# A change to a kernel

A Trainium2 kernel in raw Bass. Each change is traced through the code before it is run; then its result is given, and at the end why.

## The inputs

From the reference program:

~~~python
kernel_name = 'mk_gnn_ffn_d1_gnn_r32_7e50d7'
~~~

The reference program's inputs, by name, type and shape:

~~~text
x: float32 [3125, 256]
src: int32 [50000]
dst: int32 [50000]
L0_gnn_conv_weight: float32 [256, 256]
L0_gnn_conv_bias: float32 [256]
L0_gnn_self_weight: float32 [256, 256]
L0_gnn_bias: float32 [256]
L0_gnn_gamma: float32 [256]
L0_gnn_beta: float32 [256]
L0_ffn_gate_w: float32 [256, 8]
L0_ffn_gate_b: float32 [8]
L0_ffn_w1: float32 [8, 256, 1024]
L0_ffn_b1: float32 [8, 1024]
L0_ffn_w2: float32 [8, 1024, 256]
L0_ffn_b2: float32 [8, 256]
~~~

## The kernel

This version passes the check below. Parts that the changes do not touch are left out, as marked.

~~~python
from contextlib import ExitStack
from math import ceil
import concourse.bass as bass
from concourse import mybir
ALU = mybir.AluOpType
ACT = mybir.ActivationFunctionType
AX_X = mybir.AxisListType.X
F32 = mybir.dt.float32
F32R = mybir.dt.float32r
BF16 = mybir.dt.bfloat16
I32 = mybir.dt.int32
NT = 25
XG = 5
CN = 5
WIDE = 7
SEG = 4
AB = 4
HB = 4
EPS = 1e-5
ROUND = 12582912.0
PACK = 4096
NOWHERE = 1.0e6
FLT_MAX = 3.4028234663852886e38
CAPACITY_FACTOR = 1.25
INFINITE = 1.0e4
LAST_BANKS = (0, 1, 6, 7)
DIRECT = 15
OLD_HIGH = {15: [0], 16: [1], 17: [2], 24: [3]}
OLD_LOW = {17: [0], 18: [1], 19: [2], 24: [3]}
ONEHOTS = {15: (0, 0), 16: (0, 1), 20: (1, 0), 22: (1, 1)}
def gnn_then_moe(nc, x, src, dst, conv_w, conv_b, self_w, self_b, gamma, beta,
                 gate_w, gate_b, w1, b1, w2, b2, out):
    N, D = x.shape
    E = src.shape[0]
    NX, _, F = w1.shape
    NP = N // NT
    NCH = E // NP
    KD = D // 128
    KF = F // 128
    CAP = max(1, ceil(CAPACITY_FACTOR * N / NX))
    SLOTS = 512
    SP4 = ceil(CAP / 4)
    SC = 4 * SP4
    ROW = D + 4 + NX + D
    TOK, MEAN, RSTD, LGT, ROWX = 0, 1, 2, 4, 4 + NX
    SENT = ROWX + D
    GRP = 100
    ROWE = E // GRP
    BLK = 250
    NB = ROWE // BLK
    HALVES = ((0, KD * F), (KD * F, KD * F + KF * D))
    PAIRS = tuple((t, min(t + 2, NT)) for t in range(0, NT, 2))
    NU = len(PAIRS)
    GROUP_PAIRS = ((0, 1), (1, 3), (3, 5), (5, 7), (7, 9), (9, 11), (11, 13))
    ROUTES = tuple((PAIRS[a][0], PAIRS[z - 1][1]) for a, z in GROUP_PAIRS)
    BY_POOL = NT - 2
    TX = NT // XG
    CHUNKS = N // CN
    CPT = NP // CN
    CG = CHUNKS // NP
    SPAN = 128
    MIDR = NP // 2
    MIDW = CN // 2
    TOP = PACK - 1
    SEGS = ceil(CPT / SEG)
    LN2 = NP + 1
    WIDE_FROM = 6
    SHIFT_AT = 3
    LAG = 3
    NSPLIT, SSPLIT = 112, 112
    LO_AT = 32
# ... lines 72 to 75 left out
    def high_count(t):
        return high_order.index(t) + 1
    def low_count(t):
        return low_order.index(t) + 1
    def xw_bank(t):
        return (2, 3)[t % 2] if t <= DIRECT else (5, 4, 2, 3)[(t - DIRECT - 1) % 4]
# ... lines 82 to 84 left out
    table = nc.dram_tensor("message_table", (N, D), F32).ap()
    keys = nc.dram_tensor("edge_keys", (E,), F32).ap()
    slots = nc.dram_tensor("dispatched_rows", (NX * SLOTS, SENT), F32).ap()
    with ExitStack() as ctx:
        def sb(name, shape, dt=F32):
            return ctx.enter_context(nc.sbuf_tensor(name, shape, dt))
        def sem(name):
            return ctx.enter_context(nc.semaphore(name))
        FB = 4
# ... lines 94 to 99 left out
            def __init__(self, first, last):
                names = list(sizes)
                self.at = arena_at + sum(sizes[k] for k in names[:names.index(first)])
                self.end = arena_at + sum(sizes[k] for k in names[:names.index(last) + 1])
            def place(self, name, shape, dt=F32):
                size = 2 if dt == BF16 else 4
                for n in shape[1:]:
                    size *= n
                t = nc.alloc_sbuf_tensor_at(name, shape, dt, offset=self.at)
                self.at += ceil(size / 32) * 32
                assert self.at <= self.end, name
                return t
        XY = Part("xy", "xy").place("XY", [NP, NT, ROW])
        Y = XY[:, :, 0:D]
        X = XY[:, :, ROW - D:ROW]
        sent = XY[:, :, ROW - SENT:ROW]
        Z = Part("z", "z").place("Z", [NP, NT, D])
        YS = Part("y", "y").place("YS", [NP, NT, 2, D], F32R)
        p = Part("a", "a")
        A = [p.place(f"A{b}", [NP, NT, NP], F32R) for b in range(2)]
        p = Part("oh", "oh")
        OHR = [p.place(f"OHR{b}", [128, CPT, LN2], BF16) for b in range(2)]
        OHV = [p.place(f"OHV{b}", [128, CPT, LN2], BF16) for b in range(2)]
        last_dev = Part("oh", "oh").place("last_dev", [NP, NT - BY_POOL, 2, D])
        def dev_of(t):
            return dev[:, t % 2] if t < BY_POOL else last_dev[:, t - BY_POOL]
# ... lines 126 to 143 left out
        OHW = p.place("OHW", [128, CHUNKS, CN], BF16)
# ... lines 145 to 191 left out
        G = p.place("G", [SP4, 3, 4, SENT])
# ... lines 193 to 197 left out
        def w1_of(a):
            return a[:, 0:KD * F].rearrange("p (k f) -> p k f", k=KD)
        def w2_of(a):
            return a[:, KD * F:].rearrange("p (k d) -> p k d", k=KF)
        empty = sb("empty", [SP4, 1, SENT])
        ident = sb("ident", [128, 128])
        ident_bf = sb("ident_bf", [128, 128], BF16)
        ones = sb("ones", [NP, NP])
        ones_bf = sb("ones_bf", [128, NP], BF16)
        upper = sb("upper", [NP, NP], BF16)
        lane = sb("lane", [NP, NP])
        lane_r = sb("lane_r", [128, LN2], BF16)
        lane_v = sb("lane_v", [128, LN2], BF16)
        base = sb("base", [NP, CG])
        pack_base = sb("pack_base", [NP, CG])
        minus_top = sb("minus_top", [GRP, 1])
        tile0 = sb("tile0", [NP, NT])
        tokid = sb("tokid", [NP, NT])
        rank = sb("rank", [NP, NT, NX])
        eps = sb("eps", [128, 1])
        wg = sb("wg", [128, KD, NX])
        rows = sb("rows", [NP, 2, D])
        b1r = sb("b1r", [NX * KF + 2 * KD, 128])
        b1c = sb("b1c", [128, NX * KF + 2 * KD])
        bn = sb("bn", [128, 8, KD])
        b2x = sb("b2x", [LO_AT + NX, D], F32R)
        share = sb("share", [128, 128])
        gate_row = sb("gate_row", [NP, 1, NX])
        pick_b2 = sb("pick_b2", [LO_AT + NX, NX], F32R)
        within = sb("within", [NP, CG])
        first = sb("first", [NP, CG])
        first_i = sb("first_i", [NP, CG], I32)
        rT2 = sb("rT2", [128, CHUNKS, 2], BF16)
        vT2 = sb("vT2", [128, CHUNKS, 2], BF16)
        found = sb("found", [NP, 1])
        flag = sb("flag", [1, 1], I32)
        stats = sb("stats", [NP, NT, 6])
        mv = sb("mv", [NP, NT, 2])
        std = sb("std", [NP, NT])
        rstd = sb("rstd", [NP, NT])
        nmr = sb("nmr", [NP, NT])
        rstd1 = sb("rstd1", [NP, NT])
        sqdeg = sb("sqdeg", [NP, NT])
        sqdeg2 = sb("sqdeg2", [NP, NT])
        dinv = sb("dinv", [NP, NT])
        shift = sb("shift", [NP, D])
        bias = sb("bias", [NP, D])
        slot_i = sb("slot_i", [NP, NT], I32)
        tok_i = sb("tok_i", [SP4, 2, 4], I32)
        PS = ctx.enter_context(nc.psum_tensor("PS", [128, 8, 512], F32))
        H_BANKS = (0, 1)
        V_BANK, W_BANK, R_BANK, G_BANK = 4, 5, 6, 7
        P_BANKS = (4, 5)
        ZT_BANKS, X2_BANK, H2_BANK, LG_BANKS, CT_BANKS, S_BANK = (0, 1), 2, 3, (4, 5), (6, 7), 6
        W_AT, RV_AT, DEG_AT, BUILD_AT = 6, 9, 14, 17
        ROOTS = {2: 2, 9: 3, 14: 4}
        consts, ident_ready, search_consts = (sem(s) for s in ("consts", "ident_ready", "search_consts"))
        x_ld = [sem(f"x_ld{g}") for g in range(XG)]
        dst_ld, src_ld, wcs_ld, rows_ld, gate_ld, b1_ld, b2_ld = (
            sem(s) for s in ("dst_ld", "src_ld", "wcs_ld", "rows_ld", "gate_ld", "b1_ld", "b2_ld"))
        passed = sem("passed")
        pool_step = sem("pool_step")
        dve_step = sem("dve_step")
        past_ready, in_ready, dst_r_ready, blocks_summed, first_ready = (
            sem(s) for s in ("past_ready", "in_ready", "dst_r_ready", "blocks_summed", "first_ready"))
        key_ready, keys_stored, spans_gathered = (sem(s) for s in ("key_ready", "keys_stored", "spans_gathered"))
        w_split, v_split, w_turned, rv_turned, wT_ready, rT_ready, vT_ready = (
            sem(s) for s in ("w_split", "v_split", "w_turned", "rv_turned", "wT_ready", "rT_ready", "vT_ready"))
        ohw_ready, deg_counted, degsqrt, dinv_ready, nmr0_ready = (
            sem(s) for s in ("ohw_ready", "deg_counted", "degsqrt", "dinv_ready", "nmr0_ready"))
        found_ready, flag_ready = sem("found_ready"), sem("flag_ready")
        wcs_hi_ready, wcs_lo_ready = sem("wcs_hi_ready"), sem("wcs_lo_ready")
        b1_turned, b1_ready = sem("b1_turned"), sem("b1_ready")
        empties_stored = sem("empties_stored")
        var_ready, std_ready, rstd_ready, nmr_ready = (
            sem(s) for s in ("var_ready", "std_ready", "rstd_ready", "nmr_ready"))
        h_ready, xh_ready, h_turned, hT_hi_ready, hT_lo_ready, xw_done, xw_copied = (
            sem(s) for s in ("h_ready", "xh_ready", "h_turned", "hT_hi_ready", "hT_lo_ready", "xw_done", "xw_copied"))
        bias_ready, z_biased = sem("bias_ready"), sem("z_biased")
        y_hi_ready, y_lo_ready = sem("y_hi_ready"), sem("y_lo_ready")
        onehots, a_built, a_copied, own_added, p_done, z_half, z_done = (
            sem(s) for s in ("onehots", "a_built", "a_copied", "own_added", "p_done", "z_half", "z_done"))
        tile_summed, dev_ready, squared, acc_done, sums_done = (
            sem(s) for s in ("tile_summed", "dev_ready", "squared", "acc_done", "sums_done"))
        fx_ld, fx_deg_oh, fx_deg_mm, fx_deg, fx_sq, fx_step, fx_y, fx_stored = (
            sem(s) for s in ("fx_ld", "fx_deg_oh", "fx_deg_mm", "fx_deg", "fx_sq", "fx_step", "fx_y", "fx_stored"))
        fx_staged, fx_located, fx_gathered, fx_onehot, fx_mm, fx_added, fx_acc = (
            sem(s) for s in ("fx_staged", "fx_located", "fx_gathered", "fx_onehot", "fx_mm", "fx_added", "fx_acc"))
        bn_var, bn_std, bn_ready, z_turned, relu_ready, x2_turned, x2_ready = (
            sem(s) for s in ("bn_var", "bn_std", "bn_ready", "z_turned", "relu_ready", "x2_turned", "x2_ready"))
        out_init = sem("out_init")
        gate_centered, var2_ready, std2_ready, rstd2_ready, xT_turned, xT_ready, logits_done = (
            sem(s) for s in ("gate_centered", "var2_ready", "std2_ready", "rstd2_ready", "xT_turned", "xT_ready",
                             "logits_done"))
        picked, carried, counted, slots_ready, scattered = (
            sem(s) for s in ("picked", "carried", "counted", "slots_ready", "scattered"))
        raw_ld = [sem(f"raw_ld{half}") for half in range(2)]
        w_hi_ready, w_lo_ready = sem("w_hi_ready"), sem("w_lo_ready")
        r_ld = [sem(f"r_ld{b}") for b in range(3)]
        rows_normed = sem("rows_normed")
        r_turned, buf_hi_ready, buf_lo_ready, hid_done, hid_relu, hid_hi_ready, hid_lo_ready = (
            sem(s) for s in ("r_turned", "buf_hi_ready", "buf_lo_ready", "hid_done", "hid_relu", "hid_hi_ready",
                             "hid_lo_ready"))
        exped, probs_ready = sem("exped"), sem("probs_ready")
        ffn_done, y_copied, y_ready, finish_step = (
            sem(s) for s in ("ffn_done", "y_copied", "y_ready", "finish_step"))
        b2_zeroed, b2_hi_ready, b2_ready = sem("b2_zeroed"), sem("b2_hi_ready"), sem("b2_ready")
        placed = [sem(f"placed{b}") for b in range(2)]
        NCONST, NSEARCH = 12, 4
        block = ctx.enter_context(nc.Block())
        def one(n):
            return bass.ds(n, 1)
        def hold(eng, s, n):
            eng.wait_ge(s, n)
            eng.sem_inc(passed, 1)
        def past(n):
            return n + CREDIT
        def flat(a):
            return a.rearrange("p a d -> p (a d)")
        def seg_chunks(s):
            return range(s * SEG, min(CPT, (s + 1) * SEG))
        def split(count, at):
            return ((0, at), (at, count))
        def result(e, j):
            if e == NX - 1:
                return PS[0:SP4, LAST_BANKS[j], 0:D]
            return PS[0:SP4, 4 + 2 * (e % 2) + j // 2, j % 2 * D:(j % 2 + 1) * D]
        def count_bank(t, s):
            ring = (6, 7) if t == 0 else (0, 1, 2, 3) if t < WIDE_FROM else (0, 1, 2, 3, 6, 7)
            return ring[(SEGS * t + s) % len(ring)]
        count_banks = [count_bank(t, s) for t in range(NT) for s in range(SEGS)]
        def bank_free(n):
            return max([m + 1 for m in range(n) if count_banks[m] == count_banks[n]], default=0)
        def segments_before(t):
            if t == 0:
                return {8: (0, 1), 12: (2, 3), 16: (4, 5), 20: (6,)}
            if t + 1 < WIDE_FROM:
                return {0: (0, 1), 7: (2, 3), 14: (4, 5), 20: (6,)}
            return {0: (0, 1, 2), 11: (3, 4, 5, 6)}
        assert SEGS == 7
        @block.sync
        def _(sp):
            for c, (v, ready) in enumerate(((dst, dst_ld), (src, src_ld))):
                sp.dma_start(edges[:, c], v.rearrange("(p n) -> p n", p=GRP)).then_inc(ready, 16)
            xt = x.rearrange("(t p) d -> p t d", p=NP)
            def load_x(g):
                for a, z in split(NP, NSPLIT):
                    sp.dma_start(X[a:z, g * TX:(g + 1) * TX, :], xt[a:z, g * TX:(g + 1) * TX, :]).then_inc(x_ld[g], 16)
            for g in range(2):
                load_x(g)
            sp.wait_ge(key_ready, 1)
            sp.dma_start(keys.rearrange("(p n) -> p n", p=GRP), key[:]).then_inc(keys_stored, 16)
            for g in range(2, XG):
                load_x(g)
            for c, v in enumerate((conv_b, self_b)):
                sp.dma_start(rows[:, c], v.rearrange("(a d) -> a d", a=1).to_broadcast([NP, D])).then_inc(rows_ld, 16)
            sp.dma_start(wg[:], gate_w.rearrange("(k p) e -> p k e", p=128)).then_inc(gate_ld, 16)
            sp.dma_start(gate_row[:, 0], gate_b.rearrange("(a e) -> a e", a=1).to_broadcast([NP, NX])).then_inc(gate_ld, 16)
            sp.dma_start(b1r[0:NX * KF], b1.rearrange("e (f p) -> (e f) p", p=128)).then_inc(b1_ld, 16)
            for c, v in enumerate((gamma, beta)):
                at = NX * KF + KD * c
                sp.dma_start(b1r[at:at + KD], v.rearrange("(k p) -> k p", p=128)).then_inc(b1_ld, 16)
            sp.wait_ge(b2_zeroed, 1)
            for a in (0, LO_AT):
                sp.dma_start(b2raw[a:a + NX], b2).then_inc(b2_ld, 16)
            sp.wait_ge(consts, NCONST)
            sp.wait_ge(y_hi_ready, NT)
            for e in range(NX):
                rows_of = slots[e * SLOTS:e * SLOTS + SC, :].rearrange("(p j) c -> p j c", j=4)
                for a, z in split(SP4, SSPLIT):
                    sp.dma_start(rows_of[a:z], empty[a:z].to_broadcast([z - a, 4, SENT])).then_inc(empties_stored, 16)
            def weights(e, first=False):
                sources = (w1[one(e)].rearrange("a (k p) f -> p (a k) f", p=128),
                           w2[one(e)].rearrange("a (k p) d -> p (a k) d", p=128))
                for half, (place, source) in enumerate(zip((w1_of(raw), w2_of(raw)), sources)):
                    if not first:
                        sp.wait_ge(w_hi_ready, 2 * e - 1 + half)
                        sp.wait_ge(w_lo_ready, 2 * e - 1 + half)
                    sp.dma_start(place, source).then_inc(raw_ld[half], 16)
            def load_rows(e):
                rows_of = slots[bass.ds(e * SLOTS, SC), :].rearrange("(p j) c -> p j c", j=4)
                for a, z in split(SP4, SSPLIT):
                    sp.dma_start(G[a:z, e % 3], rows_of[a:z]).then_inc(r_ld[e % 3], 16)
            sp.wait_ge(sums_done, 1)
            weights(0, True)
            ot = out.rearrange("(t p) d -> p t d", p=NP)
            for (a_pair, z_pair), (t0, t1) in zip(GROUP_PAIRS, ROUTES):
                sp.wait_ge(x2_ready, z_pair)
                for a, z in split(NP, NSPLIT):
                    sp.dma_start(ot[a:z, t0:t1, :], X[a:z, t0:t1, :]).then_inc(out_init, 16)
            sp.wait_ge(scattered, 16 * NT)
            load_rows(0)
            weights(1)
            load_rows(1)
            load_rows(2)
            for e in range(2, NX):
# ... lines 394 to 401 left out
        def _(pool):
# ... lines 403 to 411 left out
            pool.memset(empty[:], 0.0).then_inc(pool_step, 1)
            pool.memset(ones[:], 1.0).then_inc(consts, 1)
            pool.memset(eps[:], EPS).then_inc(consts, 1)
            pool.wait_ge(pool_step, 4)
            pool.affine_select(out=ident[:], in_=ident[:], compare_op=ALU.not_equal, fill=1.0, base=0,
                               pattern=[[-1, 128]], channel_multiplier=1).then_inc(ident_ready, 1)
            pool.affine_select(out=ident_bf[:], in_=ident_bf[:], compare_op=ALU.not_equal, fill=1.0, base=0,
                               pattern=[[-1, 128]], channel_multiplier=1).then_inc(ident_ready, 1)
            pool.affine_select(out=upper[:], in_=upper[:], compare_op=ALU.is_ge, fill=0.0, base=0,
                               pattern=[[1, NP]], channel_multiplier=-1).then_inc(consts, 1)
            pool.iota(lane_r[:], [[1, LN2]], base=-MIDR, channel_multiplier=0,
                      allow_small_or_imprecise_dtypes=True).then_inc(consts, 1)
            pool.memset(lane_v[:], 0.0).then_inc(pool_step, 1)
            pool.wait_ge(pool_step, 5)
            pool.iota(lane_v[:, 0:NP], [[WIDE * PACK, NT], [PACK, CN]], base=-MIDW * PACK, channel_multiplier=0,
                      allow_small_or_imprecise_dtypes=True).then_inc(consts, 1)
            pool.iota(lane[:], [[1, NP]], base=0, channel_multiplier=0,
                      allow_small_or_imprecise_dtypes=True).then_inc(consts, 1)
            pool.iota(tile0[:], [[NP, NT]], base=0, channel_multiplier=0,
                      allow_small_or_imprecise_dtypes=True).then_inc(consts, 1)
            pool.iota(tokid[:], [[NP, NT]], base=0, channel_multiplier=1,
                      allow_small_or_imprecise_dtypes=True).then_inc(consts, 1)
            pool.iota(rank[:], [[0, NT], [-SLOTS, NX]], base=NX * SLOTS, channel_multiplier=0,
                      allow_small_or_imprecise_dtypes=True).then_inc(consts, 1)
            pool.memset(empty[:, :, TOK], NOWHERE).then_inc(consts, 1)
            pool.memset(b2raw[:], 0.0).then_inc(b2_zeroed, 1)
            pool.memset(share[:], 1.0 / D).then_inc(consts, 1)
            pool.wait_ge(ident_ready, 1)
            pool.tensor_tensor(pick_b2[:], ident[0:LO_AT + NX, 0:NX], ident[0:LO_AT + NX, LO_AT:LO_AT + NX],
                               ALU.add).then_inc(consts, 1)
            def layernorm(t):
                if t % TX == 0:
                    pool.wait_ge(rstd_ready, t // TX + 1)
                if t >= HB:
                    pool.wait_ge(h_turned, t - HB + 1)
                pool.tensor_scalar(h[:, t % HB], X[:, t, :], mv[:, t, 0:1], rstd[:, t:t + 1],
                                   ALU.subtract, ALU.mult).then_inc(h_ready, 1)
            pool.wait_ge(first_ready, 1)
            pool.wait_ge(keys_stored, 16)
            for g in range(CG):
                pool.indirect_dma_start(
                    out=kg[:, g, :], out_offset=None, in_=keys.rearrange("(a n) -> a n", a=1),
                    in_offset=bass.IndirectOffsetOnAxis(ap=first_i[:, g:g + 1], axis=1)).then_inc(spans_gathered, 16)
            for t in range(TX, NT):
                layernorm(t)
            pool.wait_ge(bias_ready, 1)
            def add_bias(g):
                if g == 0:
                    pool.wait_ge(xw_copied, NT)
                piece = Z[:, g * TX:(g + 1) * TX, :]
                pool.tensor_tensor(piece, piece, bias[:].unsqueeze(1).to_broadcast([NP, TX, D]),
                                   ALU.add).then_inc(z_biased, 1)
            def add_own(t):
                pool.wait_ge(a_copied, SEGS * (t + 1))
                own = A[(t + 1) % 2][:, t, :]
                pool.tensor_tensor(own, own.bitcast(F32), ident[0:NP, 0:NP], ALU.add).then_inc(own_added, 1)
            def accumulate(t):
                pool.wait_ge(squared, t + 1)
                pool.wait_ge(acc_done, t + 1)
                pool.tensor_tensor(acc[:], acc[:], dev[:, t % 2], ALU.add).then_inc(acc_done, 1)
            for t in range(NT):
                add_own(t)
                if t == 0:
                    pool.wait_ge(onehots, 3)
                if t < XG:
                    add_bias(t)
                if t == 0:
                    pool.memset(acc[:], 0.0).then_inc(acc_done, 1)
                if t >= LAG + 1:
                    accumulate(t - LAG - 1)
            for t in range(NT - LAG - 1, BY_POOL):
                accumulate(t)
            pool.wait_ge(flag_ready, 1)
            late = pool.value_load(flag[0:1, 0:1], min_val=0, max_val=E)
            with pool.If(late > 0):
                pool.wait_ge(z_done, NT)
                for c, v in enumerate((dst, src)):
                    pool.dma_start(fx_i[:, c], v.rearrange("(p c) -> p c", p=NP)).then_inc(fx_ld, 16)
                pool.wait_ge(fx_y, 1)
                pool.dma_start(table.rearrange("(t p) d -> p t d", p=NP), Y).then_inc(fx_stored, 16)
                pool.wait_ge(fx_stored, 16)
                with pool.Fori(0, NCH) as c:
                    hold(pool, fx_staged, c + 1)
                    pool.indirect_dma_start(
                        out=fx_G[:], out_offset=None, in_=table,
                        in_offset=bass.IndirectOffsetOnAxis(ap=fx_idx[:, 0:1], axis=0)).then_inc(fx_gathered, 16)
            for n, (t0, t1) in enumerate(ROUTES):
                pool.wait_ge(slots_ready, n + 1)
                for t in range(t0, t1):
                    if t == 0:
                        pool.wait_ge(empties_stored, 32 * NX)
                    pool.indirect_dma_start(
                        out=slots, out_offset=bass.IndirectOffsetOnAxis(ap=slot_i[:, t:t + 1], axis=0),
                        in_=sent[:, t, :], in_offset=None,
                        bounds_check=NX * SLOTS - 1, oob_is_err=False).then_inc(scattered, 16)
            pool.wait_ge(out_init, 32 * len(ROUTES))
            for e in range(NX):
                for j in range(4):
                    pool.wait_ge(y_ready, 4 * e + j + 1)
                    pool.indirect_dma_start(
                        out=out, out_offset=bass.IndirectOffsetOnAxis(ap=tok_i[:, e % 2, j:j + 1], axis=0),
                        in_=yb[:, e % 2, j, :], in_offset=None,
                        bounds_check=N - 1, oob_is_err=False).then_inc(placed[e % 2], 16)
        @block.scalar
        def _(act):
            for k in range(KD):
                act.dma_start(wcs[:, k, 0:D], conv_w[k * 128:(k + 1) * 128, :]).then_inc(wcs_ld, 16)
                act.dma_start(wcs[:, k, D:2 * D], self_w[k * 128:(k + 1) * 128, :]).then_inc(wcs_ld, 16)
            act.wait_ge(search_consts, NSEARCH)
            act.wait_ge(dst_ld, 16)
            act.activation(dst_r[:], edges[:, 0], ACT.Identity, bias=minus_top[:]).then_inc(dst_r_ready, 1)
            act.wait_ge(wcs_ld, 16 * 2 * KD)
            act.activation(wcs_hi[:], wcs[:], ACT.Copy).then_inc(wcs_hi_ready, 1)
            act.wait_ge(consts, NCONST)
            def root(g):
                act.wait_ge(var_ready, g + 1)
                act.activation(std[:, g * TX:(g + 1) * TX], mv[:, g * TX:(g + 1) * TX, 1], ACT.Sqrt,
                               bias=eps[0:NP, 0:1]).then_inc(std_ready, 1)
            def layernorm(t):
                if t >= HB:
                    act.wait_ge(h_turned, t - HB + 1)
                act.activation(h[:, t % HB], X[:, t, :], ACT.Identity, bias=nmr[:, t:t + 1],
                               scale=rstd[:, t:t + 1]).then_inc(h_ready, 1)
            def copy_hT(t):
                act.wait_ge(h_turned, t + 1)
                if t >= 2:
                    act.wait_ge(xw_done, t - 1)
                act.activation(hT_hi[:, t % 2], PS[:, H_BANKS[t % 2], 0:KD * NP].rearrange("p (k n) -> p k n", k=KD),
                               ACT.Copy).then_inc(hT_hi_ready, 1)
            def copy_xw(t):
                act.wait_ge(xw_done, t + 1)
                if t < DIRECT:
                    act.activation(Y[:, t, :], PS[0:NP, xw_bank(t), 0:D], ACT.Copy)
                else:
                    if t == DIRECT:
                        act.wait_ge(dinv_ready, 1)
                    act.activation(YS[:, t, 0, :], PS[0:NP, xw_bank(t), 0:D], ACT.Copy,
                                   scale=dinv[:, t:t + 1]).then_inc(y_hi_ready, 1)
                act.activation(Z[:, t, :], PS[0:NP, xw_bank(t), D:2 * D], ACT.Copy).then_inc(xw_copied, 1)
            def pairs(out, bank, col, n):
                return act.activation(out, PS[:, bank, col:col + n].unsqueeze(2).to_broadcast([128, n, 2]), ACT.Copy)
            def high_messages(t):
                act.activation(YS[:, t, 0, :], Y[:, t, :], ACT.Copy, scale=dinv[:, t:t + 1]).then_inc(y_hi_ready, 1)
            root(0)
            act.wait_ge(nmr0_ready, 1)
            for t in range(HB):
                layernorm(t)
            copy_hT(0)
            layernorm(HB)
            root(1)
            def copy_counts(t, s):
                act.wait_ge(a_built, SEGS * t + s + 1)
                if s == 0 and t >= 2:
                    act.wait_ge(p_done, t - 1)
                c = seg_chunks(s)
                n = len(c)
                act.activation(
                    A[(t + 1) % 2][:, :, c[0] * CN:(c[0] + n) * CN].rearrange("p q (c w) -> p c q w", w=CN),
                    PS[0:NP, count_bank(t, s), 0:n * NP].rearrange("p (c q w) -> p c q w", q=NT, w=CN),
                    ACT.Copy).then_inc(a_copied, 1)
            for t in range(NT):
                if t + 1 < NT:
                    copy_hT(t + 1)
                copy_xw(t)
                if t in ROOTS:
                    root(ROOTS[t])
                if t == W_AT + 1:
                    act.wait_ge(w_turned, 1)
                    act.activation(wT[:, 0:4 * NP], PS[:, W_BANK, 0:4 * NP], ACT.Copy)
                    act.activation(wT[:, 4 * NP:], PS[:, G_BANK, 0:NP], ACT.Copy).then_inc(wT_ready, 1)
                if t == RV_AT + 1:
                    act.wait_ge(rv_turned, 1)
                    pairs(rT2[:, 0:4 * NP], R_BANK, 0, 4 * NP)
                    pairs(rT2[:, 4 * NP:], G_BANK, NP, NP).then_inc(rT_ready, 1)
                if t == RV_AT + 2:
                    pairs(vT2[:, 0:4 * NP], V_BANK, 0, 4 * NP)
                    pairs(vT2[:, 4 * NP:], G_BANK, 2 * NP, NP).then_inc(vT_ready, 1)
                if t == W_AT + 2:
                    act.wait_ge(b2_ld, 32)
                    act.activation(b2x[:], b2raw[:], ACT.Copy).then_inc(b2_hi_ready, 1)
                if t == DEG_AT:
                    act.wait_ge(deg_counted, 1)
                    act.activation(sqdeg[:], PS[0:NP, W_BANK, 0:NT], ACT.Sqrt, bias=ones[:, 0:1]).then_inc(degsqrt, 1)
                for q in OLD_HIGH.get(t, []):
                    high_messages(q)
                if 0 <= t - BUILD_AT - 1 < SEGS:
                    copy_counts(0, t - BUILD_AT - 1)
            for q in high_order[high_order.index(NT - 1) + 1 + len(OLD_HIGH[NT - 1]):]:
                high_messages(q)
            def square(t):
                act.wait_ge(dev_ready, t + 1)
                act.activation(dev_of(t)[:, 1], dev_of(t)[:, 0], ACT.Square).then_inc(squared, 1)
# ... lines 604 to 619 left out
            def high_part(e, half):
                a, z = HALVES[half]
                act.wait_ge(raw_ld[half], 16 * (e + 1))
                if e >= 2:
                    act.wait_ge(ffn_done, 4 * (e - 1))
                act.activation(w_hi[e % 2][:, a:z], raw[:, a:z], ACT.Copy).then_inc(w_hi_ready, 1)
# ... lines 626 to 628 left out
            def relu(u):
                t0, t1 = PAIRS[u]
                n = t1 - t0
                act.wait_ge(z_turned, u + 1)
                if u >= 2:
                    act.wait_ge(x2_turned, u - 1)
                turned = PS[:, ZT_BANKS[u % 2], 0:n * KD * NP].rearrange("p (i k n) -> p i k n", i=n, k=KD)
                for k in range(KD):
                    ins = act.activation(rT[:, u % 2, 0:n, k], turned[:, :, k], ACT.Relu, bias=bn[:, 7, k:k + 1],
                                         scale=bn[:, 5, k:k + 1])
                ins.then_inc(relu_ready, 1)
            def root2(u):
                t0, t1 = PAIRS[u]
                act.wait_ge(var2_ready, u + 1)
                act.activation(std[:, t0:t1], sent[:, t0:t1, RSTD], ACT.Sqrt, bias=eps[0:NP, 0:1]).then_inc(std2_ready, 1)
            def copy_xT(u):
                n = PAIRS[u][1] - PAIRS[u][0]
                act.wait_ge(xT_turned, u + 1)
                if u >= 2:
                    act.wait_ge(logits_done, u - 1)
                act.activation(xT[:, u % 2, 0:n], PS[:, H2_BANK, 0:n * KD * NP]
                               .rearrange("p (i k n) -> p i k n", i=n, k=KD), ACT.Copy).then_inc(xT_ready, 1)
# ... lines 651 to 661 left out
            def high_rows(e):
                for k in range(KD):
                    act.wait_ge(r_turned, KD * e + k + 1)
                    act.activation(buf_hi[:, k], PS[:, k, 0:SC], ACT.Copy).then_inc(buf_hi_ready, 1)
# ... lines 666 to 680 left out
            def take_result(e, j):
                act.activation(yb[:, e % 2, j], result(e, j), ACT.Copy,
                               scale=prb[:, e % 2, j:j + 1]).then_inc(y_copied, 1)
            def exponentials(e):
                act.wait_ge(r_ld[e % 3], 32 * (e // 3 + 1))
                act.activation(e8[:, e % 2], G[:, e % 3, :, LGT:LGT + NX], ACT.Exp).then_inc(exped, 1)
            def ready_to_take(e):
                act.wait_ge(probs_ready, e + 1)
                if e >= 2:
                    act.wait_ge(placed[e % 2], 64 * (e // 2))
            high_rows(0)
            act.wait_ge(scattered, 16 * NT)
            act.wait_ge(out_init, 32 * len(ROUTES))
            for e in range(NX):
# ... lines 695 to 710 left out
        def _(pe):
# ... lines 712 to 727 left out
            def turn_h(t):
                pe.wait_ge(h_ready, t + 1)
                if t >= 2:
                    pe.wait_ge(hT_lo_ready, t - 1)
                for c in range(KD):
                    mm = pe.transpose(PS[:, H_BANKS[t % 2], c * NP:(c + 1) * NP], h[:, t % HB, c * 128:(c + 1) * 128], idn)
                mm.then_inc(h_turned, 1)
# ... lines 735 to 752 left out
            def turn_plane(bank, col, plane):
                for g in range(CG - 1):
                    pe.matmul(PS[:, bank, g * NP:(g + 1) * NP], plane[:, g], ident_bf[0:NP, 0:NP], start=True, stop=True)
                return pe.matmul(PS[:, G_BANK, col:col + NP], plane[:, CG - 1], ident_bf[0:NP, 0:NP], start=True, stop=True)
# ... lines 757 to 844 left out
            def keep_clock(bank, n):
                for _ in range(n):
                    pe.matmul(PS[0:NP, bank, 0:4 * NP].rearrange("p (c n) -> p c n", c=4), upper[:],
                              upper[:].unsqueeze(1).to_broadcast([NP, 4, NP]), start=True, stop=True)
            def turn_z(u):
                if u >= 2:
                    pe.wait_ge(relu_ready, u - 1)
                t0, t1 = PAIRS[u]
                for t in range(t0, t1):
                    for k in range(KD):
                        c = (t - t0) * KD + k
                        mm = pe.transpose(PS[:, ZT_BANKS[u % 2], c * NP:(c + 1) * NP], Y[:, t, k * 128:(k + 1) * 128], idn)
                mm.then_inc(z_turned, 1)
            def column_sums(source, c, first=False):
                for k in range(KD):
                    mm = pe.matmul(PS[:, S_BANK, c * KD + k:c * KD + k + 1], source[:, c, k * 128:(k + 1) * 128],
                                   ones[:, 0:1], start=(first and k == 0), stop=False, skip_group_check=True)
                return mm
# ... lines 863 to 880 left out
            def turn_back(u):
                pe.wait_ge(relu_ready, u + 1)
                if u >= 1:
                    pe.wait_ge(x2_ready, u)
                for i in range(PAIRS[u][1] - PAIRS[u][0]):
                    for k in range(KD):
                        mm = pe.transpose(PS[0:NP, X2_BANK, i * D + k * 128:i * D + (k + 1) * 128], rT[:, u % 2, i, k],
                                          ident[:])
                mm.then_inc(x2_turned, 1)
            def turn_x2(u):
                t0, t1 = PAIRS[u]
                if u >= 1:
                    pe.wait_ge(xT_ready, u)
                keep_clock(H2_BANK, 2)
                pe.wait_ge(x2_ready, u + 1)
                for t in range(t0, t1):
                    for k in range(KD):
                        c = (t - t0) * KD + k
                        mm = pe.transpose(PS[:, H2_BANK, c * NP:(c + 1) * NP], X[:, t, k * 128:(k + 1) * 128], idn)
                mm.then_inc(xT_turned, 1)
# ... lines 901 to 915 left out
                def counts(t):
                    return PS[0:NP, bank, (t - t0) * NX:(t1 - t0) * NX].rearrange("p (t e) -> p t e", e=NX)
                def add(row, after, start=False, stop=False):
                    return pe.matmul(counts(after), ones_bf[0:NP], row.unsqueeze(1).to_broadcast([NP, t1 - after, NX]),
                                     start=start, stop=stop, skip_group_check=True)
# ... lines 921 to 942 left out
            def turn_rows(e):
                for k in range(KD):
                    for j in range(4):
                        if k == 0:
                            pe.wait_ge(rows_normed, 4 * e + j + 1)
                        mm = pe.transpose(PS[:, k, j * SP4:(j + 1) * SP4], normed[:, j, k * 128:(k + 1) * 128],
                                          ident[0:SP4, 0:SP4])
                    mm.then_inc(r_turned, 1)
# ... lines 951 to 967 left out
            def bias_row(e, j):
                pe.matmul(result(e, j), pick_b2[:, e:e + 1].to_broadcast([LO_AT + NX, SP4]), b2x[:],
                          start=(e == NX - 1 or j % 2 == 0), stop=False, skip_group_check=True)
            def add_hidden(e, j, f):
                cols = slice(j * SP4, (j + 1) * SP4)
                h, l = w2_of(w_hi[e % 2]), w2_of(w_lo[e % 2])
                o = result(e, j)
                pe.matmul(o, hid_hi[:, f, cols], h[:, f], start=False, stop=False, skip_group_check=True)
                pe.matmul(o, hid_hi[:, f, cols], l[:, f], start=False, stop=False, skip_group_check=True)
                return pe.matmul(o, hid_lo[:, f, cols], h[:, f], start=False, stop=(f == KF - 1), skip_group_check=True)
            def results_ready(e):
                pe.wait_ge(w_hi_ready, 2 * e + 2)
                pe.wait_ge(w_lo_ready, 2 * e + 2)
                if e >= 2:
                    pe.wait_ge(y_copied, 4 * (e - 1))
            pe.wait_ge(xT_ready, NU)
            pe.wait_ge(scattered, 16 * NT)
            keep_clock(H2_BANK, 14)
            turn_rows(0)
# ... lines 987 to 1007 left out
        def _(dve):
            done = [0]
            def link(ins):
                done[0] += 1
                ins.then_inc(dve_step, 1)
                dve.wait_ge(dve_step, done[0])
            def layer_stats(g, ready):
                for t in range(g * TX, (g + 1) * TX):
                    ins = dve.bn_stats(stats[:, t], X[:, t, :])
                link(ins)
                for t in range(g * TX, (g + 1) * TX):
                    ins = dve.bn_aggr(mv[:, t], stats[:, t])
                ins.then_inc(ready, 1)
            def layer_rstd(g, root):
                dve.wait_ge(root, g + 1)
                return dve.reciprocal(rstd[:, g * TX:(g + 1) * TX], std[:, g * TX:(g + 1) * TX])
            def norms(g):
                dve.wait_ge(x_ld[g], 32)
                layer_stats(g, var_ready)
            def low_hT(t):
                dve.wait_ge(hT_hi_ready, t + 1)
                if t >= 2:
                    dve.wait_ge(xw_done, t - 1)
                dve.tensor_tensor(hT_lo[:, t % 2], PS[:, H_BANKS[t % 2], 0:KD * NP].rearrange("p (k n) -> p k n", k=KD),
                                  hT_hi[:, t % 2].bitcast(F32), ALU.subtract).then_inc(hT_lo_ready, 1)
            def rstd_of(g):
                layer_rstd(g, std_ready).then_inc(rstd_ready, 1)
# ... lines 1035 to 1060 left out
            link(layer_rstd(0, std_ready))
            dve.sem_inc(rstd_ready, 1)
            dve.scalar_tensor_tensor(out=nmr[:, 0:TX], in0=mv[:, 0:TX, 0], scalar=-1.0, in1=rstd[:, 0:TX], op0=ALU.mult,
                                     op1=ALU.mult).then_inc(nmr0_ready, 1)
# ... lines 1065 to 1080 left out
            link(dve.tensor_scalar(kw_bf[:], kt[:], (ROUND + MIDW) * PACK, None, ALU.subtract))
            dve.sem_inc(w_split, 1)
            low_hT(6)
            link(dve.scalar_tensor_tensor(out=ks[:], in0=kt[:], scalar=ROUND * PACK, in1=ku[:], op0=ALU.subtract,
# ... lines 1085 to 1120 left out
            def onehot_tile(t):
                if t >= 2:
                    dve.wait_ge(a_built, SEGS * (t - 1))
                for half in range(2):
                    ins = onehot_half(t, half)
                ins.then_inc(onehots, 1)
            def onehot_half(t, half):
                oh, numbers, lanes = ((OHR, rT2, lane_r), (OHV, vT2, lane_v))[half]
                return dve.tensor_tensor(
                    oh[t % 2][:].rearrange("e c (l u) -> e c l u", u=2),
                    numbers[:, t * CPT:(t + 1) * CPT, :].unsqueeze(2).to_broadcast([128, CPT, LN2 // 2, 2]),
                    lanes[:].rearrange("e (l u) -> e l u", u=2).unsqueeze(1).to_broadcast([128, CPT, LN2 // 2, 2]),
                    ALU.is_equal)
            def low_messages(t):
                dve.wait_ge(y_hi_ready, high_count(t))
                dve.scalar_tensor_tensor(out=YS[:, t, 1, :], in0=Y[:, t, :], scalar=dinv[:, t:t + 1],
                                         in1=YS[:, t, 0, :].bitcast(F32), op0=ALU.mult,
                                         op1=ALU.subtract).then_inc(y_lo_ready, 1)
            def low_direct(t):
                dve.wait_ge(xw_copied, t + 1)
                dve.scalar_tensor_tensor(out=YS[:, t, 1, :], in0=PS[0:NP, xw_bank(t), 0:D], scalar=dinv[:, t:t + 1],
                                         in1=YS[:, t, 0, :].bitcast(F32), op0=ALU.mult,
                                         op1=ALU.subtract).then_inc(y_lo_ready, 1)
# ... lines 1144 to 1159 left out
            def finish_tile(t):
                dve.wait_ge(p_done, t + 1)
                if t % TX == 0:
                    dve.wait_ge(z_biased, t // TX + 1)
                p = PS[0:NP, P_BANKS[t % 2], 0:2 * D]
                dve.scalar_tensor_tensor(out=Y[:, t, :], in0=p[:, 0:D], scalar=dinv[:, t:t + 1],
                                         in1=Z[:, t, :], op0=ALU.mult, op1=ALU.add).then_inc(z_half, 1)
                dve.wait_ge(z_half, t + 1)
                dve.scalar_tensor_tensor(out=Y[:, t, :], in0=p[:, D:2 * D], scalar=dinv[:, t:t + 1],
                                         in1=Y[:, t, :], op0=ALU.mult, op1=ALU.add).then_inc(z_done, 1)
            def deviate(t):
                if 2 <= t < BY_POOL:
                    dve.wait_ge(acc_done, t)
                dve.wait_ge(z_done, t + 1)
                dve.tensor_tensor(dev_of(t)[:, 0], Y[:, t, :], shift[:], ALU.subtract).then_inc(dev_ready, 1)
            def add_normed(t):
                dve.tensor_scalar(X[:, t, :], X[:, t, :], rstd1[:, t:t + 1], nmr[:, t:t + 1], ALU.mult,
                                  ALU.add).then_inc(xh_ready, 1)
# ... lines 1178 to 1204 left out
            with dve.If(late > 0):
                steps = 0
                def settle(ins):
                    nonlocal steps
                    steps += 1
                    ins.then_inc(fx_step, 1)
                    dve.wait_ge(fx_step, steps)
# ... lines 1212 to 1231 left out
                settle(dve.tensor_tensor(Y, Y, sqdeg[:].unsqueeze(2).to_broadcast([NP, NT, D]), ALU.mult))
                dve.sem_inc(fx_y, 1)
                for t in range(NT):
                    ins = dve.scalar_tensor_tensor(out=Z[:, t, :], in0=Y[:, t, :], scalar=dinv[:, t:t + 1],
# ... lines 1236 to 1253 left out
                    settle(dve.tensor_tensor(dev[:, 0, 0], Z[:, t, :], shift[:], ALU.subtract))
                    settle(dve.tensor_tensor(dev[:, 0, 1], dev[:, 0, 0], dev[:, 0, 0], ALU.mult))
                    settle(dve.tensor_tensor(acc[:], acc[:], dev[:, 0], ALU.add))
                settle(dve.memset(last_dev[:], 0.0))
                dve.sem_inc(fx_acc, 1)
            dve.wait_ge(xh_ready, NT)
            dve.wait_ge(sums_done, 1)
            dve.wait_ge(b1_ready, 1)
            offset, square, var, root, inverse, scale, mean, lift = (bn[:, c] for c in range(8))
            gains, lifts = (b1c[:, NX * KF + KD * c:NX * KF + KD * (c + 1)] for c in range(2))
            link(dve.tensor_scalar(offset, PS[:, S_BANK, 0:KD], 1.0 / N, None, ALU.mult))
            dve.tensor_tensor(mean, PS[:, S_BANK, 2 * KD:3 * KD], offset, ALU.add)
            link(dve.tensor_tensor(square, offset, offset, ALU.mult))
            dve.scalar_tensor_tensor(out=var, in0=PS[:, S_BANK, KD:2 * KD], scalar=1.0 / N, in1=square,
                                     op0=ALU.mult, op1=ALU.subtract).then_inc(bn_var, 1)
            dve.wait_ge(bn_std, 1)
            link(dve.reciprocal(inverse, root))
            link(dve.tensor_tensor(scale, inverse, gains, ALU.mult))
            link(dve.tensor_tensor(mean, mean, scale, ALU.mult))
            dve.tensor_tensor(lift, lifts, mean, ALU.subtract).then_inc(bn_ready, 1)
            def residual(u):
                t0, t1 = PAIRS[u]
                dve.wait_ge(x2_turned, u + 1)
                dve.tensor_tensor(X[:, t0:t1, :], PS[0:NP, X2_BANK, 0:(t1 - t0) * D].rearrange("p (t d) -> p t d", d=D),
                                  X[:, t0:t1, :], ALU.add).then_inc(x2_ready, 1)
                dve.wait_ge(x2_ready, u + 1)
                for t in range(t0, t1):
                    ins = dve.bn_stats(stats[:, t], X[:, t, :])
                link(ins)
                for t in range(t0, t1):
                    ins = dve.bn_aggr(sent[:, t, MEAN:MEAN + 2], stats[:, t])
                ins.then_inc(var2_ready, 1)
            def layer_norms(u):
                t0, t1 = PAIRS[u]
                dve.wait_ge(std2_ready, u + 1)
                dve.reciprocal(sent[:, t0:t1, RSTD], std[:, t0:t1]).then_inc(rstd2_ready, 1)
            def low_part(e, half):
                a, z = HALVES[half]
                dve.wait_ge(w_hi_ready, 2 * e + half + 1)
                dve.tensor_tensor(w_lo[e % 2][:, a:z], raw[:, a:z], w_hi[e % 2][:, a:z].bitcast(F32),
                                  ALU.subtract).then_inc(w_lo_ready, 1)
            def choose(n):
                t0, t1 = ROUTES[n]
                best, chosen = v25[:, 0, t0:t1], v25[:, 1, t0:t1]
                def wide(a):
                    return a.unsqueeze(2).to_broadcast([NP, t1 - t0, NX])
                logit = PS[0:NP, LG_BANKS[n % 2], 0:(t1 - t0) * NX].rearrange("p (t e) -> p t e", e=NX)
                below, work = sent[:, t0:t1, LGT:LGT + NX], lg[:, t0:t1]
                dve.wait_ge(logits_done, GROUP_PAIRS[n][1])
                dve.wait_ge(rstd2_ready, GROUP_PAIRS[n][1])
                link(dve.tensor_tensor(work, logit, wide(sent[:, t0:t1, RSTD]), ALU.mult))
                link(dve.tensor_tensor(work, work, gate_row[:].to_broadcast([NP, t1 - t0, NX]), ALU.add))
                link(dve.tensor_reduce(best, work, AX_X, ALU.max))
                link(dve.tensor_tensor(below, work, wide(best), ALU.subtract))
                link(dve.scalar_tensor_tensor(out=work, in0=below, scalar=0.0, in1=rank[:, t0:t1], op0=ALU.is_equal,
                                              op1=ALU.mult))
                link(dve.tensor_reduce(chosen, work, AX_X, ALU.max))
                dve.tensor_tensor(pick[:, t0:t1], work, wide(chosen), ALU.is_equal).then_inc(picked, 1)
            def total(n):
                if n + 1 == len(ROUTES):
                    return
                t0, t1 = ROUTES[n]
                dve.wait_ge(picked, n + 1)
                picks = pick[:, t0:t1].rearrange("p t e -> p e t")
                if n == 0:
                    link(dve.tensor_reduce(taken[:], picks, AX_X, ALU.add))
                    dve.tensor_copy(carry[:, 0], taken[:]).then_inc(carried, 1)
                else:
                    link(dve.tensor_reduce(taken[:], picks, AX_X, ALU.add))
                    dve.wait_ge(carried, n)
                    dve.tensor_tensor(carry[:, n % 2], taken[:], carry[:, (n - 1) % 2], ALU.add).then_inc(carried, 1)
            def place(n):
                t0, t1 = ROUTES[n]
                chosen, place, lost = (v25[:, c, t0:t1] for c in range(1, 4))
                work = lg[:, t0:t1]
                counts = PS[0:NP, CT_BANKS[n % 2], 0:(t1 - t0) * NX].rearrange("p (t e) -> p t e", e=NX)
                dve.wait_ge(picked, n + 1)
                dve.wait_ge(counted, n + 1)
                link(dve.tensor_tensor(work, counts, pick[:, t0:t1], ALU.mult))
                link(dve.tensor_reduce(place, work, AX_X, ALU.add))
                dve.tensor_scalar(lost, place, float(CAP), NOWHERE, ALU.is_gt, ALU.mult)
                link(dve.scalar_tensor_tensor(out=place, in0=place, scalar=float(NX * SLOTS - 1), in1=chosen,
                                              op0=ALU.add, op1=ALU.subtract))
                dve.tensor_tensor(slot_i[:, t0:t1], place, lost, ALU.add).then_inc(slots_ready, 1)
            for i in range(NU + 2):
                if i < NU:
                    residual(i)
                groups = [n for n, (a, z) in enumerate(GROUP_PAIRS) if i == z + 1]
                for n in groups:
                    choose(n)
                if i < NU:
                    layer_norms(i)
                for n in groups:
                    place(n)
                    total(n)
            for half in range(2):
                low_part(0, half)
            def norm_rows(e, j0, j1):
                dve.wait_ge(r_ld[e % 3], 32 * (e // 3 + 1))
                if e >= 1:
                    dve.wait_ge(r_turned, KD * e)
                for j in range(j0, j1):
                    dve.tensor_scalar(normed[:, j], G[:, e % 3, j, ROWX:], G[:, e % 3, j, MEAN:MEAN + 1],
                                      G[:, e % 3, j, RSTD:RSTD + 1], ALU.subtract, ALU.mult).then_inc(rows_normed, 1)
            def low_rows(e):
                for k in range(KD):
                    dve.wait_ge(buf_hi_ready, KD * e + k + 1)
                    dve.tensor_tensor(buf_lo[:, k], PS[:, k, 0:SC], buf_hi[:, k].bitcast(F32),
                                      ALU.subtract).then_inc(buf_lo_ready, 1)
            def low_hidden(e, f):
                dve.wait_ge(hid_hi_ready, KF * e + f + 1)
                dve.tensor_tensor(hid_lo[:, f], hid[:, f % 2], hid_hi[:, f].bitcast(F32),
                                  ALU.subtract).then_inc(hid_lo_ready, 1)
            finished = [0]
            def then(ins):
                finished[0] += 1
                ins.then_inc(finish_step, 1)
                dve.wait_ge(finish_step, finished[0])
            def tokens(e):
                dve.wait_ge(r_ld[e % 3], 32 * (e // 3 + 1))
                if e >= 2:
                    dve.wait_ge(placed[e % 2], 64 * (e // 2))
                then(dve.tensor_copy(tok_i[:, e % 2], G[:, e % 3, :, TOK]))
            def probabilities(e):
                dve.wait_ge(exped, e + 1)
                then(dve.tensor_reduce(sum8[:, e % 2], e8[:, e % 2], AX_X, ALU.add))
                dve.reciprocal(prb[:, e % 2], sum8[:, e % 2]).then_inc(probs_ready, 1)
            def take_result(e, j):
                then(dve.tensor_scalar(yb[:, e % 2, j], result(e, j), prb[:, e % 2, j:j + 1], None, ALU.mult))
                dve.sem_inc(y_copied, 1)
            def beyond(e, j0, j1):
                y = yb[:, e % 2, j0:j1].rearrange("p j d -> p (j d)")
                fa, fb = fin_a[:, j0 * D:j1 * D], fin_b[:, j0 * D:j1 * D]
                then(dve.tensor_scalar(fa, y, FLT_MAX, None, ALU.is_le))
                then(dve.scalar_tensor_tensor(out=fb, in0=y, scalar=-FLT_MAX, in1=fa, op0=ALU.is_ge, op1=ALU.subtract))
                then(dve.tensor_scalar(fb, fb, INFINITE, None, ALU.mult))
            def finite(e, j0, j1):
                y = yb[:, e % 2, j0:j1].rearrange("p j d -> p (j d)")
                fa, fb = fin_a[:, j0 * D:j1 * D], fin_b[:, j0 * D:j1 * D]
                then(dve.scalar_tensor_tensor(out=fa.bitcast(I32), in0=y, scalar=-FLT_MAX, in1=fa,
                                              op0=ALU.is_ge, op1=ALU.mult))
                then(dve.copy_predicated(fb, fa.bitcast(I32), y))
                dve.tensor_tensor(yb[:, e % 2, j0:j1], fb.rearrange("p (j d) -> p j d", d=D),
                                  G[:, e % 3, j0:j1, ROWX:], ALU.add).then_inc(y_ready, j1 - j0)
            def finish(e, j0, j1):
                dve.wait_ge(y_copied, 4 * e + j1)
                beyond(e, j0, j1)
                finite(e, j0, j1)
            NORM_AT = ((0, 1), (4, 5))
            norm_rows(0, 0, 4)
            low_rows(0)
            for e in range(NX - 1):
                for f in range(KF):
                    low_hidden(e, f)
                    if f in NORM_AT[e == 0]:
                        j = 2 * NORM_AT[e == 0].index(f)
                        norm_rows(e + 1, j, j + 2)
                    if e >= 1 and f == KF // 2 - 1:
                        low_part(e, 1)
                    if e >= 1 and f == KF // 2:
                        probabilities(e - 1)
                low_rows(e + 1)
                low_part(e + 1, 0)
                if e >= 1:
                    tokens(e - 1)
                    finish(e - 1, 0, 4)
            e = NX - 1
            for f in range(KF):
                low_hidden(e, f)
                if f == 0:
                    probabilities(e - 1)
                    tokens(e - 1)
                    dve.wait_ge(probs_ready, e)
                    dve.wait_ge(ffn_done, 4 * e)
                elif f == KF // 2 - 1:
                    low_part(e, 1)
                elif f in (1, 5):
                    take_result(e - 1, f // 4)
                    beyond(e - 1, f // 4, f // 4 + 1)
                elif f in (2, 6):
                    finite(e - 1, f // 4, f // 4 + 1)
            probabilities(e)
            tokens(e)
            for j in range(2, 4):
                take_result(e - 1, j)
                beyond(e - 1, j, j + 1)
                finite(e - 1, j, j + 1)
            for j in range(4):
                finish(e, j, j + 1)
INPUTS = ["x", "src", "dst", "L0_gnn_conv_weight", "L0_gnn_conv_bias", "L0_gnn_self_weight", "L0_gnn_bias",
          "L0_gnn_gamma", "L0_gnn_beta", "L0_ffn_gate_w", "L0_ffn_gate_b", "L0_ffn_w1", "L0_ffn_b1",
          "L0_ffn_w2", "L0_ffn_b2"]
def kernel(**inputs):
# ... lines 1447 to 1451 left out
    for name in INPUTS:
        a = np.ascontiguousarray(inputs[name])
        arrays[f"in_{name}"] = a
        args.append(nc.dram_tensor(f"in_{name}", a.shape, mybir.dt.from_np(a.dtype), kind="ExternalInput").ap())
    shape = arrays["in_x"].shape
    args.append(nc.dram_tensor("out", shape, F32, kind="ExternalOutput").ap())
# ... lines 1458 to 1461 left out
~~~

## The check

Each version is built for the chip and then run in the instruction-level simulator with its race detector on. The run must end, and the outputs must be finite and agree with the reference within bounds. A version can fail by a data race, a semaphore race, a deadlock, NaN or inf, wrong values, a read of memory that it has not written, or a refusal by the build. The simulator fills memory that was never written with NaN and refuses most reads of bytes that still belong to an earlier tile. The race detector takes semaphore waits and drains, with what follows from them, as order. Queue order serves between TensorE's matmuls and transposes, except in the row-tile case below; on another engine it does not order a compute instruction's write after an earlier compute instruction's read, whatever the distance. It also counts as data races, when nothing orders them, two engines on one PSUM bank and 32-partition quadrant, reads included; two matmuls from different row tiles of one tiling mode into one bank and quadrant; and two Pool instructions in which different Q7 cores both read or both write the same 16 partitions, the cores being counted from each operand's start partition. A wait on an engine's compute instruction covers its earlier compute instructions. Most reads of SBUF or PSUM bytes last written under another tensor's name are refused, padding included.

## Change 1, to the kernel above

~~~diff
--- before.py
+++ after.py
@@ -1346,6 +1346,7 @@
                 for n in groups:
                     place(n)
                     total(n)
+            dve.wait_ge(scattered, 16 * (NT - 2))
             for half in range(2):
                 low_part(0, half)
             def norm_rows(e, j0, j1):
~~~

### Trace

1. The diff has one hunk, inside the DVE block. After the loop `for i in range(NU + 2)` and before the two `low_part(0, half)` calls it adds `dve.wait_ge(scattered, 16 * (NT - 2))`. With `NT = 25` the threshold is 16 * 23 = 368. No buffer, bank, shape or index changes. Only the semaphore `scattered` gains a new waiter, on DVE.

2. Who increments `scattered`? Only the Pool loop `for n, (t0, t1) in enumerate(ROUTES)` does, through `pool.indirect_dma_start(... in_=sent[:, t, :] ...).then_inc(scattered, 16)`. PAIRS is (0,2), (2,4), ..., (22,24), (24,25), so NU = 13. ROUTES from `GROUP_PAIRS` is (0,2), (2,6), (6,10), (10,14), (14,18), (18,22), (22,25). The increments number 2+4+4+4+4+4+3 = 25, for a total of 400. The threshold 368 is reachable.

3. Can the new wait block its own producers? The scatters need `pool.wait_ge(slots_ready, n + 1)`, up to 7. `place(n)` runs at i = z + 1. For n = 0, z = 1, i = 2. For n = 3, z = 7, i = 8. For n = 6, z = 13, i = 14, the last value of `range(15)`. All seven `slots_ready` increments are therefore issued on DVE before the new wait.

4. Does anything else on the way to the scatters need what comes after the wait, namely `low_part(0, ·)` and its `w_lo_ready`? Before its first scatter Pool waits on `empties_stored` at 32 * NX. SP stores those rows after `y_hi_ready` at NT, long before this point. SP waits on `w_lo_ready` first in `weights(1)`, which follows SP's own `sp.wait_ge(scattered, 16 * NT)`. PE's printed `results_ready` also follows its wait on all the scatters. ACT's middle part is left out in places, but its printed uses of `w_lo_ready` are none. No cycle appears, so a deadlock is not indicated.

5. Does the wait disturb data order? It only delays DVE. `low_part(0, half)` still waits for `w_hi_ready` before it reads `raw` and `w_hi`. Waits are added and none is taken away, so no read loses its ordering and no new bytes are read.

6. Which increments can meet 368? Pool issues scatters t = 0, 1, then 2 to 5, and so on. Between them stand only the `slots_ready` waits, which DVE's `place` satisfies without looking at any scatter's completion. Pool never waits on `scattered` between issues. In the last route, (22,25), DMAs 22, 23 and 24 are issued with nothing between them. When DVE reaches the new wait all 25 may be in flight.

7. Is 368 then the completion of scatters 0 to 22? The Trainium skill's DMA page says that a DMA's 16 increments come from engines finishing independently, that completion is not FIFO per issuing engine, and that with two DMAs in flight on one semaphore an intermediate count can be filled by the later one's increments. Here 368 can be met by DMAs 0 to 22, or by 0 to 21 plus 23, or by 0 to 21 plus 24, or by mixed shares. That is a wait which different increments can meet.

8. Could a later event order the last two scatters behind the wait? DMAs 23 and 24 are issued from Pool after `slots_ready` reaches 7, which DVE produced before the wait. Nothing that DVE does after the wait gates them. Their increments of `scattered` are unordered with the new wait.

9. Compare the other waits on this semaphore. SP, ACT and PE all use `16 * NT` = 400, the complete total, which only all 25 increments can meet. `out_init` is likewise awaited at its full `32 * len(ROUTES)`. `placed[e % 2]` at 64 * (e // 2) is intermediate, but the next batch on that semaphore is issued only after `y_ready` for e, which follows that wait in `tokens(e)`. The new wait has no such gate, so those patterns do not excuse it.

10. Weighing: no deadlock, no data race and no value change follows from the printed lines, since nothing after the wait relies on the 23 scatters in particular. The one fault is the partial threshold with two surplus DMAs outstanding, and it is there whatever the timing, because no edge excludes the alternatives. The forecast is a semaphore race on `scattered` at DVE's wait for 368. The remaining doubt is whether the detector treats scatters of one Pool queue as completing in order.

Verdict before the run: it fails with a semaphore race (chance of passing: 14 in 100).

### Result

The version failed with a semaphore race.

~~~text
SemaphoreRace: DVE (I-7015) waits for semaphore $206 scattered >= 368, which can be met by Pool (I-520) (incremented it to 16), Pool (I-523) (incremented it to 32), Pool (I-527) (incremented it to 48), Pool (I-530) (incremented it to 64), Pool (I-533) (incremented it to 80), Pool (I-536) (incremented it to 96), Pool (I-540) (incremented it to 112), Pool (I-543) (incremented it to 128), Pool (I-546) (incremented it to 144), Pool (I-549) (incremented it to 160), Pool (I-553) (incremented it to 176), Pool (I-556) (incremented it to 192), Pool (I-559) (incremented it to 208), Pool (I-562) (incremented it to 224), Pool (I-566) (incremented it to 240), Pool (I-569) (incremented it to 256), Pool (I-572) (incremented it to 272), Pool (I-575) (incremented it to 288), Pool (I-579) (incremented it to 304), Pool (I-582) (incremented it to 320), Pool (I-585) (incremented it to 336), Pool (I-588) (inc
~~~

## Trying a fix

Steps 6 to 8 found it: DVE's wait (I-7015) for semaphore $206 `scattered` >= 368 counts 23 of 25 scatters possibly in flight together. The message, cut at `(inc`, lists Pool increments from I-520. The repair must count all: 16 * 25 = 400, as the other printed waits do.

~~~diff
--- before.py
+++ after.py
@@ -1347,5 +1347,5 @@
                     place(n)
                     total(n)
-            dve.wait_ge(scattered, 16 * (NT - 2))
+            dve.wait_ge(scattered, 16 * NT)
             for half in range(2):
                 low_part(0, half)
~~~

At 400 only the complete set of 25 scatters meets the wait, so no surplus increment can stand in for another. DVE still holds both low parts until scatters land. The new risk is a deadlock through the last two scatters, but all seven `slots_ready` increments come before the wait and no printed Pool wait before them needs later DVE work. Left-out ACT and PE lines leave a small doubt. Chance of passing: 95 in 100.

The patched version passed the check.

The run confirms that a threshold of 400, which takes every scatter's increments, removes the race and brings no deadlock; the patched version was not run on a chip. The patch cures the fault and keeps the wait before `low_part(0, half)`. It gives up the overlap that 368 meant to leave: scatters 23 and 24 can no longer be outstanding when DVE starts those parts. No other printed wait on `scattered` needs mending. The try's "must" is too strong: a partial count could stay if the last two scatters were issued only after the wait, or after the 23 counted scatters had completed.

## Why change 1 failed

The rule comes from the check, and the Trainium skill's DMA page supports it: DMAs in flight on one semaphore can fill each other's count. Before the change DVE had no printed wait on `scattered`, and the printed waits of other engines took the full total. On a chip the partial wait would likely only delay DVE, since `low_part` reads `raw` and `w_hi` under their own wait; not run.

The trace in hindsight. The forecast was right. Steps 6 to 8 decided it, and they hold. Step 9 is incomplete: its account of `placed` covers DVE's wait in `tokens(e)` and does not treat ACT's own wait in `ready_to_take(e)`. The failing run settles step 10's doubt: the checker does not take scatters of one Pool queue as completing in order. Step 4 rested partly on left-out ACT and PE lines; the patched version's pass shows that the wait, even at the full total, closes no cycle.

To carry over. When a wait is added on a semaphore that several DMAs raise, check every increment that the threshold does not count. It is safe when it is ordered after the wait or after the increments that the wait counts; when it is ordered after neither, it can stand in for a counted one, and the count names no particular DMA. A threshold at the full total leaves no such increment.
